# A change to a kernel

A Trainium2 kernel in Tile for eight cores. Each change is traced through the code before it is run; then its result is given, and at the end why.

## The inputs

From the reference program:

~~~python
kernel_name = 'mk_prb_d2_jaxref_r4_7aa8d6'
~~~

The reference program's inputs, by name, type and shape, before any split over the cores:

~~~text
L0_attn_x: bfloat16 [2, 2048, 256]
L0_attn_w_qkv: bfloat16 [256, 768]
L0_attn_w_out: bfloat16 [256, 256]
L0_ffn_w1: bfloat16 [1024, 256]
L0_ffn_b1: bfloat16 [1024]
L0_ffn_w2: bfloat16 [256, 1024]
L0_ffn_b2: bfloat16 [256]
L1_attn_time_mix_k: bfloat16 [256]
L1_attn_time_mix_v: bfloat16 [256]
L1_attn_time_mix_r: bfloat16 [256]
L1_attn_W_k: bfloat16 [256, 256]
L1_attn_W_v: bfloat16 [256, 256]
L1_attn_W_r: bfloat16 [256, 256]
L1_attn_W_o: bfloat16 [256, 256]
L1_attn_time_decay: bfloat16 [256]
L1_attn_time_first: bfloat16 [256]
L1_ffn_router: bfloat16 [256, 8]
L1_ffn_experts_gate: bfloat16 [8, 256, 128]
L1_ffn_experts_up: bfloat16 [8, 256, 128]
L1_ffn_experts_down: bfloat16 [8, 128, 256]
L1_ffn_shared_gate: bfloat16 [256, 256]
L1_ffn_shared_up: bfloat16 [256, 256]
L1_ffn_shared_down: bfloat16 [256, 256]
~~~

## The kernel

This version passes the check below. Parts that the changes do not touch are left out, as marked.

~~~python
import numpy as np
import ml_dtypes
import concourse.bass as bass
import concourse.tile as tile
from concourse import mybir
F32 = mybir.dt.float32
BF = mybir.dt.bfloat16
I32 = mybir.dt.int32
ALU = mybir.AluOpType
ACTF = mybir.ActivationFunctionType
P = 128
NCH = 4
CH = 512
BLK = 128
HB = BLK + 1
SL = 130
GROUPS = [list(range(8))]
NEG = -1.0e30
ONES = float(np.array([1.0, 1.0], ml_dtypes.bfloat16).view(np.float32)[0])
def input_shard_spec():
    return {"L0_attn_x": ("core_a", None, None)}
def _tables():
    T, D = 2048, 16
    inv = 1.0 / (10000.0 ** (np.arange(0, D, 2, dtype=np.float32) / np.float32(D)))
    fr = np.outer(np.arange(T, dtype=np.float32), inv.astype(np.float32)).astype(np.float32)
    cos, sin = np.cos(fr).T, np.sin(fr).T
    c16 = np.repeat(cos, 2, axis=0)
    s16 = np.repeat(sin, 2, axis=0).copy()
    s16[0::2] *= -1.0
    tq = np.tile(np.concatenate([c16, s16], 0), (4, 1))
    tc_ = np.tile(c16, (8, 1))
    ts_ = np.tile(s16, (8, 1))
    return [np.ascontiguousarray(a).astype(ml_dtypes.bfloat16) for a in (tq, tc_, ts_)]
class CountedPE:
    def __init__(self, eng):
        self.eng, self.cols = eng, 0.0
    def matmul(self, out, lhsT, rhs, **kw):
        part = lhsT.partition_size() / 128.0 if out.partition_size() > 32 else 0.25
        self.cols += part * out.free_size()
        return self.eng.matmul(out, lhsT=lhsT, rhs=rhs, **kw)
    def transpose(self, out, src, ident):
        self.cols += out.free_size()
        return self.eng.transpose(out, src, ident)
def kernel(tc, ins, outs):
    nc = tc.nc
    out = outs[0]
    V, S, G, SY = nc.vector, nc.scalar, nc.gpsimd, nc.sync
    PE = CountedPE(nc.tensor)
# ... lines 49 to 62 left out
    with ctx:
        cp = ctx.enter_context(tc.sbuf_pool(name="const", bufs=1))
        wk = ctx.enter_context(tc.sbuf_pool(name="work", bufs=2))
        pp = ctx.enter_context(tc.sbuf_pool(name="probs", bufs=5))
        ps_s = ctx.enter_context(tc.psum_pool(name="ps_s", bufs=2))
        ps_pv = ctx.enter_context(tc.psum_pool(name="ps_pv", bufs=1))
        ps_mm = ctx.enter_context(tc.psum_pool(name="ps_mm", bufs=3))
        def mm_tile():
            return ps_mm.tile([P, 512], F32, name="mm")
        def tr_tile():
            t = ps_mm.tile([P, 1024], BF, name="trp", tag="mm")
            return t
        ET = mybir.EngineType
        ctx.enter_context(tc.manual_schedule(engines={ET.PE, ET.Activation, ET.DVE, ET.Pool, ET.SP}))
        def after(inst, dep):
            tc.add_manual_dep(inst.ins if hasattr(inst, "ins") else inst, (dep.ins if hasattr(dep, "ins") else dep).name,
                              mybir.DependencyInfo(mybir.DependencyClass.Sync, mybir.DependencyReason.DATA), reason="order")
        xo = cp.tile([P, 4, 256], BF, name="xo")
        for c in range(4):
            (SY if c == 0 else G).dma_start(out=xo[:, c, :], in_=x[bass.ds(j * BLK + CH * c, BLK), :])
        cst = cp.tile([P, 3 * P], BF, name="cst")
        SY.dma_start(out=cst[:], in_=cst_d[:, :])
        ident, causal, onesm = cst[:, 0:P], cst[:, P:2 * P], cst[:, 2 * P:3 * P]
        wqkv = ins["L0_attn_w_qkv"]
        wraw = cp.tile([P, 2, 3, 64], BF, name="wraw")
        for s in range(3):
            S.dma_start(out=wraw[:, :, s, :], in_=wqkv.rearrange("(k p) c -> p k c", p=P)[:, :, bass.ds(j * 64 + 256 * s, 64)])
        tq = cp.tile([P, 2048], BF, name="tq")
        tcos = cp.tile([P, 2048], BF, name="tcos")
        tsin = cp.tile([P, 2048], BF, name="tsin")
        def rope_load(c):
            for d, t in ((tq_d, tq), (tc_d, tcos), (ts_d, tsin)):
                SY.dma_start(out=t[:, CH * c:CH * (c + 1)], in_=d[:, CH * c:CH * (c + 1)])
        rope_load(0)
        w1n = cp.tile([P, 8, 256], BF, name="w1n")
        def mid_loads(dep):
            after(SY.dma_start(out=w1n[:], in_=ins["L0_ffn_w1"].rearrange("(n p) d -> p n d", p=P)), dep)
            rope_load(1)
        w2n = cp.tile([P, 2, 1024], BF, name="w2n")
        xh = cp.tile([4, 256], BF, name="xh")
        hm = cp.tile([P, 4], F32, name="hm")
        vecb = cp.tile([P, 24], BF, name="vecb")
        vec = cp.tile([P, 24], F32, name="vec")
        wn = cp.tile([P, 4, 2, 256], BF, name="wn")
        wout = cp.tile([P, 4, 256], BF, name="wout")
        gate = cp.tile([P, 2, 8, P], BF, name="gate")
        up = cp.tile([P, 2, 8, P], BF, name="up")
        down = cp.tile([P, 8, 256], BF, name="down")
        sgu = cp.tile([P, 2, 2, 256], BF, name="sgu")
        sdown = cp.tile([P, 2, 256], BF, name="sdown")
        rout = cp.tile([P, 2, 8], BF, name="rout")
        rout32 = cp.tile([P, 2, 8], F32, name="rout32")
# ... lines 115 to 117 left out
        def mid2_loads(dep):
            after(SY.dma_start(out=w2n[:], in_=ins["L0_ffn_w2"].rearrange("(n p) d -> p n d", p=P)), dep)
            SY.dma_start(out=vecb[:, 0:8], in_=ins["L0_ffn_b1"].rearrange("(n p) -> p n", p=P))
            for i, n in enumerate(("L0_ffn_b2", "L1_attn_time_mix_k", "L1_attn_time_mix_v", "L1_attn_time_mix_r",
                                   "L1_attn_time_decay", "L1_attn_time_first")):
                SY.dma_start(out=vecb[:, 8 + 2 * i:10 + 2 * i], in_=ins[n].rearrange("(n p) -> p n", p=P))
            for i, n in enumerate(("W_k", "W_v", "W_r", "W_o")):
                SY.dma_start(out=wn[:, i, :, :], in_=ins["L1_attn_" + n].rearrange("(n p) d -> p n d", p=P))
            SY.dma_start(out=xh[0:1, :], in_=x[bass.ds((j * BLK + 2047) % 2048, 1), :])
            for c in range(1, 4):
                SY.dma_start(out=xh[c:c + 1, :], in_=x[bass.ds(j * BLK + (CH * c - 1), 1), :])
            for hh in range(4):
                SY.dma_start(out=wout[32 * hh:32 * hh + 16, :, :],
                             in_=ins["L0_attn_w_out"].rearrange("(g r) c -> r g c", r=64)[16 * hh:16 * hh + 16, :, :])
            rope_load(2)
        def late_loads(dep):
            after(SY.dma_start(out=hm[:], in_=hm_d[bass.ds(pid, 1), :, :].rearrange("a p f -> (a p) f")), dep)
            SY.dma_start(out=rout[:], in_=ins["L1_ffn_router"].rearrange("(k p) e -> p k e", p=P))
            for t, n in ((gate, "experts_gate"), (up, "experts_up")):
                for k in range(2):
                    SY.dma_start(out=t[:, k, :, :], in_=ins["L1_ffn_" + n][:, k * P:(k + 1) * P, :].rearrange("e p d -> p e d"))
            SY.dma_start(out=down[:], in_=ins["L1_ffn_experts_down"].rearrange("e p d -> p e d"))
            for i, n in enumerate(("shared_gate", "shared_up")):
                SY.dma_start(out=sgu[:, i, :, :], in_=ins["L1_ffn_" + n].rearrange("(k p) d -> p k d", p=P))
            SY.dma_start(out=sdown[:], in_=ins["L1_ffn_shared_down"].rearrange("(k p) d -> p k d", p=P))
            rope_load(3)
        def rsqrt(vin, shape, pool, nm):
            y = pool.tile(shape, F32, name=nm + "y")
            V.tensor_scalar(y[:], vin, 1e-5, None, op0=ALU.add)
            G.tensor_tensor(y[:], y[:], neg_half[:], op=ALU.pow)
            return y
        wqk = cp.tile([P, 2, 3, 4, 32], BF, name="wqk")
        def wqk_prep():
            for k in range(2):
                q4 = wraw[:, k, 0, :].rearrange("p (h d) -> p h d", d=16)
                k4 = wraw[:, k, 1, :].rearrange("p (h d) -> p h d", d=16)
                for dst, lo, src, sw in ((0, 0, q4, 0), (0, 16, q4, 1), (1, 0, k4, 0), (1, 16, k4, 0), (2, 0, k4, 1), (2, 16, k4, 1)):
                    o = wqk[:, k, dst, :, lo:lo + 16]
                    if sw:
                        G.tensor_copy(o[:, :, 0:16:2], src[:, :, 1:16:2])
                        V.tensor_copy(o[:, :, 1:16:2], src[:, :, 0:16:2])
                    else:
                        (V if lo == 0 else G).tensor_copy(o, src)
        qT = cp.tile([P, 2048], BF, name="qT")
        kTz = [cp.tile([P, 2048], BF, name=f"kT{i}") for i in range(2)]
        half_mask = cp.tile([P, 2], F32, name="half_mask")
        head_ones = cp.tile([P, 4], BF, name="head_ones")
        nrm = cp.tile([P, 4], F32, name="nrm")
        obuf = cp.tile([P, 4 * CH], BF, name="obuf")
        vv = cp.tile([P, 16, 4, 32], BF, name="vv")
        xs = [cp.tile([P, 2, P], BF, name=f"xs{c}") for c in range(4)]
        xg = [cp.tile([P, 8, 2, P], BF, name=f"xg{c}") for c in range(4)]
        xlast = cp.tile([P, 40, 2], BF, name="xlast")
        eps = cp.tile([P, 1], F32, name="eps")
        V.memset(eps[:], 1e-5)
        neg_half = cp.tile([P, 2], F32, name="neg_half")
        V.memset(neg_half[:], -0.5)
        def ownln(c0, c1, between=None):
            n_ = c1 - c0
            st = wk.tile([P, n_, 6], F32, name=f"st{c0}", bufs=1)
            mv = wk.tile([P, n_, 2], F32, name=f"mv{c0}", bufs=1)
# ... lines 179 to 182 left out
            rs = wk.tile([P, n_], F32, name=f"rs{c0}", bufs=1)
# ... lines 184 to 187 left out
            xn = wk.tile([P, n_, 256], BF, name=f"xn{c0}", bufs=1)
            for n in range(n_):
                V.tensor_scalar(xn[:, n, :], xo[:, c0 + n, :], mv[:, n, 0:1], rs[:, n:n + 1], op0=ALU.subtract, op1=ALU.mult)
            for n in range(n_):
                tp = tr_tile()
                for m in range(2):
                    PE.transpose(tp[:, m * P:(m + 1) * P], xn[:, n, m * P:(m + 1) * P], ident)
                last = S.copy(xs[c0 + n][:], tp[:, 0:256].rearrange("p (m t) -> p m t", m=2))
            return last
        def xgather(c):
            with tc.collective(replica_groups=GROUPS, shared_outs=[xg[c][:]], sems=1) as cc:
                (sem,) = cc.sems
                inc = cc.remote_dma_broadcast_einops(xg[c][:], xs[c][:], remote_sem=sem, repeat="R p k t -> S p R k t")
                cc.wait_inc(sem, inc, acquire=[xg[c][:]])
        def xlast_copy(c):
            return G.tensor_copy(xlast[:, 8 + 8 * c:16 + 8 * c, :], xg[c][:, :, :, P - 1])
        def prep(c):
            tcols = slice(CH * c, CH * (c + 1))
            def xr(k):
                return xg[c][:, bass.ds(grp * 4, 4), k, :]
            def proj(w):
                pt = mm_tile()
                for k in range(2):
                    PE.matmul(pt[:], lhsT=wqk[:, k, w, :, :].rearrange("p h d -> p (h d)"), rhs=xr(k), start=(k == 0), stop=(k == 1))
                return pt
            V.tensor_tensor(qT[:, tcols], proj(0)[:], tq[:, tcols], op=ALU.mult)
            sqq = wk.tile([P, 2, CH], BF, name="sqq", bufs=1)
            G.tensor_tensor(sqq[:, 0, :], qT[:, tcols], qT[:, tcols], op=ALU.mult)
            yield 1
            ka = wk.tile([P, CH], BF, name="ka", bufs=1)
            V.tensor_tensor(ka[:], proj(1)[:], tcos[:, tcols], op=ALU.mult)
            yield 1
            kb = wk.tile([P, CH], BF, name="kb", bufs=1)
            V.tensor_tensor(kb[:], proj(2)[:], tsin[:, tcols], op=ALU.mult)
            V.tensor_tensor(ka[:], ka[:], kb[:], op=ALU.add)
            G.tensor_tensor(sqq[:, 1, :], ka[:], ka[:], op=ALU.mult)
            for i in range(2):
                V.tensor_scalar(kTz[i][:, tcols], ka[:], half_mask[:, i:i + 1], None, op0=ALU.mult)
            yield 1
            pv = mm_tile()
            for n in range(4):
                for k in range(2):
                    PE.matmul(pv[:, n * 64:(n + 1) * 64], lhsT=xg[c][:, bass.ds(grp * 4 + n, 1), k, :].rearrange("p a t -> p (a t)"), rhs=wraw[:, k, 2, :],
                              start=(k == 0), stop=(k == 1))
            V.tensor_copy(vv[:, 4 * c:4 * c + 4, :, 0:16], pv[:, 0:256].rearrange("p (n h d) -> p n h d", n=4, h=4))
            yield 1
            for i in range(2):
                for n in range(4):
                    PE.matmul(pv[:, 256 + 16 * i + 4 * n:260 + 16 * i + 4 * n], lhsT=sqq[:, i, n * P:(n + 1) * P], rhs=head_ones[:],
                              start=True, stop=True, skip_group_check=True)
            V.tensor_reduce(nrm[:, c:c + 1], pv[:, 256:288], axis=mybir.AxisListType.X, op=ALU.max)
            yield 1
        osend = [cp.tile([P, 8, SL], BF, name=f"osend{i}") for i in range(2)]
        ohalo = cp.tile([P, 1], BF, name="ohalo")
        V.memset(ohalo[:], 0.0)
        recvs = [cp.tile([P, 8, SL], BF, name=f"recv{i}") for i in range(3)]
        pvts = {}
        def qk(c, kb, hp):
            r = kb - 4 * c
            qs = 128 * r if r > 0 else 0
            n = 512 - qs
            sc = ps_s.tile([P, 2, 512], F32, name="sc")
            for h2 in range(2):
                rows = slice(64 * h2, 64 * h2 + 64)
                PE.matmul(sc[:, h2, 0:n], lhsT=kTz[hp][rows, kb * P:(kb + 1) * P],
                          rhs=qT[rows, CH * c + qs:CH * (c + 1)], start=True, stop=(r < 0), skip_group_check=True)
            if r >= 0:
                for h2 in range(2):
                    PE.matmul(sc[:, h2, 0:P], lhsT=ident, rhs=causal, start=False, stop=True, skip_group_check=True)
            pr = pp.tile([P, 2, 512], BF, name="pr")
            S.activation(pr[:, :, 0:n], sc[:, :, 0:n], ACTF.Exp, scale=0.25)
            return pr
        def pv_mm(c, kb, prs):
            r = kb - 4 * c
            qs = 128 * r if r > 0 else 0
            n = 512 - qs
            if kb == 0:
                pvts[c] = ps_pv.tile([P, 512], F32, name="pvt")
            pvt = pvts[c]
            for hp in range(2):
                for h2 in range(2):
                    h = hp + 2 * h2
                    PE.matmul(pvt[32 * h:32 * h + 32, qs:512], lhsT=vv[:, kb, h, :], rhs=prs[hp][:, h2, 0:n],
                              start=(kb == 0), stop=(kb == 4 * c + 3), skip_group_check=True)
        safe = {}
        def normalise(pvt, dst):
            ot = wk.tile([P, 16, 32], F32, name="ot", bufs=1)
            V.transpose(ot[:].rearrange("p b r -> p (b r)"), pvt[:])
            rc = wk.tile([P, 16], F32, name="rc")
            V.reciprocal(rc[:], ot[:, :, 16])
            yield 1
            V.tensor_tensor(on[:, :, 0:16], ot[:, :, 0:16], rc[:].unsqueeze(2).to_broadcast([P, 16, 16]), op=ALU.mult)
            V.transpose(dst, on[:].rearrange("p b r -> p (b r)"))
        def norm(c):
            slot = CH * (c % 2)
            yield from normalise(pvts[c], obuf[:, slot:slot + CH])
            yield 1
            os_ = osend[c % 2]
            own = os_[:, bass.ds(grp * 4, 4), :]
            off = slot if c < 2 else safe["flag"] * (2 * CH) + slot
            ob = obuf[:, slot:slot + CH] if c < 2 else obuf[:, bass.ds(off, CH)]
            V.tensor_copy(own[:, :, 1:HB], ob.rearrange("p (s t) -> p s t", s=4))
            V.tensor_copy(own[:, 1:4, 0:1], ob.rearrange("p (s t) -> p s t", s=4)[:, 0:3, P - 1:P])
            V.tensor_copy(own[:, 0:1, 0:1], ohalo[:].unsqueeze(1))
            V.tensor_copy(ohalo[:], obuf[:, slot + 511:slot + 512] if c < 2 else obuf[:, bass.ds(off + 511, 1)])
            rv = recvs[c % 3]
            with tc.collective(replica_groups=GROUPS, shared_outs=[rv[:]], sems=1) as cc:
                (sem,) = cc.sems
                inc = cc.remote_dma_broadcast_einops(rv[:], os_[:], remote_sem=sem, rearrange="R p S t -> S p R t")
                cc.wait_inc(sem, inc, acquire=[rv[:]])
            yield 1
        def guard_flag():
            ind = wk.tile([P, 1], BF, name="ind", bufs=1)
            mx = wk.tile([P, 1], F32, name="gmx", bufs=1)
            V.tensor_reduce(mx[:], nrm[:], axis=mybir.AxisListType.X, op=ALU.max)
            V.tensor_scalar(ind[:], mx[:], 240.0, None, op0=ALU.is_gt)
            pt = mm_tile()
            PE.matmul(pt[0:1, 0:1], lhsT=ind[:], rhs=head_sum[:], start=True, stop=True)
            fl = wk.tile([1, 1], I32, name="fl", bufs=1)
            V.tensor_scalar(fl[:], pt[0:1, 0:1], 1.0, None, op0=ALU.min)
            safe["flag"] = nc.values_load(fl[0:1, 0:1], engines=[ET.PE, ET.Activation, ET.DVE, ET.Pool, ET.SP], min_val=0, max_val=1)
        def safe_attention():
            pr = xg[0][:].rearrange("p a k t -> p (a k t)")
            prT = xg[1][:].rearrange("p a k t -> p (a k) t")
            for c in range(4):
                pvt = ps_pv.tile([P, 512], F32, name="pvt")
                for qb in range(4):
                    g = 4 * c + qb
                    nk = g + 1
                    for h in range(4):
                        hp, rows = h % 2, slice(64 * (h // 2), 64 * (h // 2) + 64)
                        tiles = []
                        for s in range((nk + 3) // 4):
                            if s % 2 == 0:
                                tiles.append(ps_s.tile([P, 2, 512], F32, name="sc"))
                            n = min(512, nk * P - 512 * s)
                            last = s == (nk - 1) // 4
                            PE.matmul(tiles[-1][:, s % 2, 0:n], lhsT=qT[rows, g * P:(g + 1) * P], rhs=kTz[hp][rows, 512 * s:512 * s + n],
                                      start=True, stop=not last, skip_group_check=True)
                            if last:
                                PE.matmul(tiles[-1][:, s % 2, n - P:n], lhsT=causal, rhs=ident, start=False, stop=True, skip_group_check=True)
                        m = wk.tile([P, 4], F32, name="rowmax")
                        flat = []
                        for i, t in enumerate(tiles):
                            flat.append(t[:].rearrange("p b n -> p (b n)")[:, 0:min(1024, nk * P - 1024 * i)])
                            V.tensor_reduce(m[:, i:i + 1], flat[-1], axis=mybir.AxisListType.X, op=ALU.max)
                        if len(tiles) == 2:
                            V.tensor_tensor(m[:, 0:1], m[:, 0:1], m[:, 1:2], op=ALU.max)
                        V.tensor_scalar(m[:, 2:3], m[:, 0:1], -0.25, None, op0=ALU.mult)
                        for i, f in enumerate(flat):
                            S.activation(pr[:, 1024 * i:1024 * i + f.free_size()], f, ACTF.Exp, scale=0.25, bias=m[:, 2:3])
                        for b0 in range(0, nk, 8):
                            tp = tr_tile()
                            nb = min(8, nk - b0)
                            for b in range(nb):
                                PE.transpose(tp[:, b * P:(b + 1) * P], pr[:, (b0 + b) * P:(b0 + b + 1) * P], ident)
                            V.tensor_copy(prT[:, b0:b0 + nb, :].rearrange("p a t -> p (a t)"), tp[:, 0:nb * P])
                        for kb in range(nk):
                            PE.matmul(pvt[32 * h:32 * h + 32, qb * P:(qb + 1) * P], lhsT=vv[:, kb, h, :], rhs=prT[:, kb, :],
                                      start=(kb == 0), stop=(kb == nk - 1), skip_group_check=True)
                for _ in normalise(pvt, obuf[:, CH * c:CH * (c + 1)]):
                    pass
        def guard():
            with tc.If(safe["flag"] > 0):
                safe_attention()
        w1T = cp.tile([P, 2, 1024], BF, name="w1T")
        w2T = cp.tile([P, 8, 256], BF, name="w2T")
        hg = wk.tile([P, 8, 2, 2 * HB], BF, name="hg", bufs=1)
        al1 = cp.tile([P, 8], F32, name="al1")
        wAB = cp.tile([P, 3, 2, 2, 256], BF, name="wAB")
        woT = cp.tile([P, 2, 256], BF, name="woT")
        woc = cp.tile([P, 4, 256], BF, name="woc")
        fb = cp.tile([P, 2, 4, HB], F32, name="fb")
        fbc = cp.tile([P, 2, 4, HB], F32, name="fbc")
        wdec_rep = cp.tile([P, 2, P], F32, name="wdec_rep")
        w128 = cp.tile([P, 2, 4], F32, name="w128")
        wcum = cp.tile([P, 2, P], F32, name="wcum")
        uwc = cp.tile([P, 8], F32, name="uwc")
        on = cp.tile([P, 16, 32], BF, name="on")
        al2 = cp.tile([P, 2], F32, name="al2")
        om = cp.tile([P, 6], F32, name="om")
        rsum = cp.tile([P, 4], F32, name="rsum")
        fbb = cp.tile([P, 2, 4, HB], BF, name="fbb")
        def memsets():
# ... lines 372 to 376 left out
            G.memset(xlast[:, 0:8, :], 0.0)
            G.memset(head_ones[:], 0.0)
            for h in range(4):
                G.memset(head_ones[32 * h:32 * h + 32, h:h + 1], 1.0)
            for i in range(2):
                for h in range(4):
                    G.memset(half_mask[32 * h:32 * h + 32, i:i + 1], float(h % 2 == i))
            G.memset(on[:, :, 16:32], 0.0)
        def memsets2():
            dep = G.memset(zz[:], 0.0)
            G.memset(pcar[:], NEG)
            G.memset(qcar[:], 0.0)
            for i in range(2):
                G.memset(qls[i][:, :, 0:1], 0.0)
                G.memset(qas[i][:, :, 0:1], 1.0)
            return dep
        sg1, sg2 = hg[:].rearrange("p m h t -> p (m h t)")[:, 0:2048].rearrange("p (n d) -> p n d", n=8), w2n
        def abs_mean(dst, src, n, step, size):
            for i in range(0, n, step):
                V.tensor_reduce(dst[:, i:i + step], src[:, i:i + step, :], axis=mybir.AxisListType.X, op=ALU.add, apply_absolute_value=True)
                yield 1
            G.tensor_scalar(dst[:], dst[:], 1.0 / size, None, op0=ALU.mult)
        def wprep():
            for m in range(2):
                tp = tr_tile()
                for n in range(8):
                    PE.transpose(tp[:, n * P:(n + 1) * P], sg1[:, n, m * P:(m + 1) * P], ident)
                V.tensor_copy(w1T[:, m, :], tp[:])
                yield 1
            yield from abs_mean(al2, w2n, 2, 1, 1024)
            S.activation(sg2[:], w2n[:], ACTF.Sign)
            yield 1
            for n in range(2):
                tp = tr_tile()
                for kk in range(8):
                    PE.transpose(tp[:, kk * P:(kk + 1) * P], sg2[:, n, kk * P:(kk + 1) * P], ident)
                V.tensor_copy(w2T[:, :, n * P:(n + 1) * P], tp[:].rearrange("p (k d) -> p k d", k=8))
                yield 1
        def wprep2():
            consts()
            yield 1
            for i in range(4):
                tp = tr_tile()
                for m in range(2):
                    for n in range(2):
                        PE.transpose(tp[:, m * 256 + n * P:m * 256 + (n + 1) * P], wn[:, i, n, m * P:(m + 1) * P], ident)
                for m in range(2):
                    src = tp[:, m * 256:(m + 1) * 256]
                    if i == 3:
                        V.tensor_scalar(woT[:, m, :], src, 0.5 / (1.0 + 1e-9), None, op0=ALU.mult)
                    else:
                        V.tensor_scalar(wAB[:, i, 0, m, :], src, mixv[i][:, m:m + 1], None, op0=ALU.mult)
                        V.tensor_scalar(wAB[:, i, 1, m, :], src, om[:, 2 * i + m:2 * i + m + 1], None, op0=ALU.mult)
                yield 1
            for g in range(0, 4, 2):
                V.tensor_reduce(rsum[:, g:g + 2], wout[:, g:g + 2, :], axis=mybir.AxisListType.X, op=ALU.add)
                yield 1
            V.tensor_scalar(rsum[:], rsum[:], 1.0 / 256, None, op0=ALU.mult)
            for g in range(4):
                V.tensor_scalar(woc[:, g, :], wout[:, g, :], rsum[:, g:g + 1], None, op0=ALU.subtract)
            for m in range(2):
                V.tensor_tensor_scan(wcum[:, m, :], wdec_rep[:, m, :], zz[:], 0.0, op0=ALU.add, op1=ALU.add)
            G.tensor_copy(rout32[:], rout[:])
            G.tensor_scalar(sdown[:], sdown[:], 0.5, None, op0=ALU.mult)
            yield 1
        def consts():
            G.tensor_copy(vec[:, 0:20], vecb[:, 0:20])
            for m in range(2):
                G.tensor_scalar(wdec_rep[:, m, :], zz[:], wdec[:, m:m + 1], None, op0=ALU.add)
            G.tensor_scalar(w128[:], wdec_rep[:, :, 0:4], 128.0, None, op0=ALU.mult)
            uw = wk.tile([P, 2], F32, name="uw", bufs=1)
            G.tensor_tensor(uw[:], wdec, ufirst, op=ALU.add)
            G.tensor_scalar(uwc[:, 0:2], uw[:], 30.0, None, op0=ALU.add)
            G.tensor_scalar(uwc[:, 2:4], uw[:], -30.0, None, op0=ALU.add)
            G.tensor_scalar(uwc[:, 4:6], uw[:], -0.5, None, op0=ALU.mult)
            G.tensor_scalar(uwc[:, 6:8], wdec, -1.0, None, op0=ALU.mult)
            G.tensor_scalar(om[:], vec[:, 10:16], -1.0, 1.0, op0=ALU.mult, op1=ALU.add)
        def ffn_in():
            for c in range(4):
                G.tensor_copy(xno[:, :, c, 1:HB], xs[c][:])
                G.tensor_copy(xno[:, :, c, 0:1], xlast[:, bass.ds(grp * 4 + (j + 3) % 4 + (j + 3) // 4 * 8 + 8 * c, 1), :].rearrange("p a k -> p k a"))
            yield 1
            for m in range(2):
                tp = tr_tile()
                for c in range(4):
                    PE.transpose(tp[:, c * P:(c + 1) * P], xo[:, c, m * P:(m + 1) * P], ident)
                PE.transpose(tp[:, 512:516], xh[:, m * P:(m + 1) * P], ident[0:4, 0:4])
                V.tensor_copy(xoT[:, m, :, 1:HB], tp[:, 0:512].rearrange("p (c t) -> p c t", c=4))
                V.tensor_copy(xoT[:, m, :, 0:1], tp[:, 512:516].unsqueeze(2))
                yield 1
        xno = wk.tile([P, 2, 4, HB], BF, name="xno", bufs=1)
        xoT = wk.tile([P, 2, 4, HB], BF, name="xoT", bufs=1)
        def ffn_hidden(m):
            if True:
                ph = ps_s.tile([P, 2, 512], F32, name="sc")
                for half in range(2):
                    for k in range(2):
                        PE.matmul(ph[:, half, 0:2 * HB], lhsT=w1T[:, k, m * P:(m + 1) * P],
                                  rhs=xno[:, k, 2 * half:2 * half + 2, :].rearrange("p c t -> p (c t)"), start=(k == 0), stop=(k == 1))
                S.activation(hg[:, m, :, :], ph[:, :, 0:2 * HB], ACTF.Gelu, bias=b1[:, m:m + 1], scale=al1[:, m:m + 1])
        def ffn_out():
            for half in range(2):
                for n in range(2):
                    pf = mm_tile()
                    for k in range(8):
                        PE.matmul(pf[:, 0:2 * HB], lhsT=w2T[:, k, n * P:(n + 1) * P], rhs=hg[:, k, half, :], start=(k == 0), stop=(k == 7))
                    V.scalar_tensor_tensor(fb[:, n, 2 * half:2 * half + 2, :].rearrange("p c t -> p (c t)"), pf[:, 0:2 * HB], al2[:, n:n + 1],
                                           xoT[:, n, 2 * half:2 * half + 2, :].rearrange("p c t -> p (c t)"), op0=ALU.mult, op1=ALU.add)
                    V.tensor_scalar(fbb[:, n, 2 * half:2 * half + 2, :].rearrange("p c t -> p (c t)"), fb[:, n, 2 * half:2 * half + 2, :].rearrange("p c t -> p (c t)"),
                                    b2[:, n:n + 1], None, op0=ALU.add)
                    yield 1
                pm = mm_tile()
                for n in range(2):
                    PE.matmul(pm[:, 0:2 * HB], lhsT=onesm, rhs=fbb[:, n, 2 * half:2 * half + 2, :].rearrange("p c t -> p (c t)"), start=(n == 0), stop=(n == 1))
                for n in range(2):
                    V.scalar_tensor_tensor(fbc[:, n, 2 * half:2 * half + 2, :].rearrange("p c t -> p (c t)"),
                                           fb[:, n, 2 * half:2 * half + 2, :].rearrange("p c t -> p (c t)"), b2[:, n:n + 1], pm[:, 0:2 * HB],
                                           op0=ALU.add, op1=ALU.subtract)
                yield 1
        pcar = cp.tile([P, 2, 1], F32, name="pcar")
        qcar = cp.tile([P, 2, 1], F32, name="qcar")
        zz = cp.tile([P, P], F32, name="zz")
        qls = [cp.tile([P, 2, P + 1], F32, name=f"ql{i}") for i in range(2)]
        qas = [cp.tile([P, 2, P + 1], F32, name=f"qa{i}") for i in range(2)]
        def exchange(src, shape, nm):
            dst = wk.tile([P, 8] + shape, F32, name=nm)
            with tc.collective(replica_groups=GROUPS, shared_outs=[dst[:]], sems=1) as cc:
                (sem,) = cc.sems
                inc = cc.remote_dma_broadcast_einops(dst[:], src[:], remote_sem=sem, repeat="R p f -> S p R f")
                cc.wait_inc(sem, inc, acquire=[dst[:]])
            return dst
        def piece(c):
# ... lines 509 to 511 left out
            E = V if tail else G
            def mm_tile():
                return ps_s.tile([P, 2, 512], F32, name="sc")[:, 0, :] if tail else ps_mm.tile([P, 512], F32, name="mm")[:]
# ... lines 515 to 519 left out
            xc = wk.tile([P, 2, HB], F32, name="xc")
            V.tensor_tensor(xc[:], pa.rearrange("p (n t) -> p n t", n=2)[:, :, 0:HB], fbc[:, :, c, :], op=ALU.add)
            sq = wk.tile([P, 2, HB], BF, name="sq")
# ... lines 523 to 530 left out
            rsh = wk.tile([P, 2], BF, name="rsh")
# ... lines 532 to 538 left out
            xb = wk.tile([P, 2, HB], BF, name="xn1b")
# ... lines 540 to 544 left out
            xnf = wk.tile([P, 2, P], F32, name="xn1f")
# ... lines 546 to 548 left out
            for i in range(3):
# ... lines 550 to 561 left out
                if i == 1:
                    kv = wk.tile([P, 2, 2, P], F32, name="kv")
                    V.tensor_copy(kv[:].rearrange("p a e t -> p (a e t)"), pkv)
                    kk, v_ = kv[:, 0], kv[:, 1]
                    pl = wk.tile([P, 2, P + 1], F32, name="pl")
                    for m in range(2):
                        V.tensor_tensor_scan(pl[:, m, 1:], wdec_rep[:, m, :], kk[:, m, :], NEG, op0=ALU.add, op1=ALU.max)
                    pe_ = wk.tile([P, 2], F32, name="pend")
# ... lines 570 to 574 left out
            rt = wk.tile([P, 2, P], F32, name="rt")
            S.activation(rt[:], pr3[:, 0:256].rearrange("p (e t) -> p e t", e=2), ACTF.Tanh, scale=0.5)
            lg = wk.tile([P, 8], F32, name="lg")
            V.tensor_copy(lg[:], pr3[:, 256:264])
            kw = wk.tile([P, 2, P], F32, name="kw", bufs=1)
            for m in range(2):
                V.tensor_scalar(kw[:, m, :], kk[:, m, :], uwc[:, 6 + m:7 + m], None, op0=ALU.add)
            acts = wk.tile([P, 10, P], BF, name="acts")
            def gu(g, which):
                units = list(range(4 * g, min(4 * g + 4, 10)))
                pt = mm_tile()
                for ui, u in enumerate(units):
                    for k in range(2):
                        lt = (gate, up)[which][:, k, u, :] if u < 8 else sgu[:, which, k, (u - 8) * P:(u - 7) * P]
                        PE.matmul(pt[:, ui * P:(ui + 1) * P], lhsT=lt, rhs=xb[:, k, 1:HB], start=(k == 0), stop=(k == 1))
                return pt
            def gate_act(g, pg):
                w = 512 if g < 2 else 256
                th = wk.tile([P, 512], BF, name="th")
                S.activation(th[:, 0:w], pg[:, 0:w], ACTF.Tanh, scale=0.5)
                s1 = wk.tile([P, 512], BF, name="s1")
                V.scalar_tensor_tensor(s1[:, 0:w], th[:, 0:w], 1.0, pg[:, 0:w], op0=ALU.add, op1=ALU.mult)
                return s1
            def up_act(g, s1, pu):
                w = 512 if g < 2 else 256
                units = list(range(4 * g, min(4 * g + 4, 10)))
                V.tensor_tensor(acts[:, units[0]:units[0] + len(units), :].rearrange("p e t -> p (e t)"), s1[:, 0:w], pu[:, 0:w], op=ALU.mult)
            yield 1
            t8 = wk.tile([P, 8], F32, name="t8")
            V.max(t8[:], lg[:])
            nm = wk.tile([P, 1], F32, name="nm")
# ... lines 606 to 608 left out
            ex = wk.tile([P, 8], F32, name="ex")
            sm = wk.tile([P, 1], F32, name="sm")
# ... lines 611 to 614 left out
            chain = wk.tile([P, 2, 5], F32, name="pchain")
# ... lines 616 to 621 left out
            d2 = wk.tile([P, 2, P], F32, name="d2", bufs=1)
            V.tensor_tensor(d2[:], pl[:, :, 0:P], kw[:], op=ALU.subtract)
            ee = wk.tile([P, 3, 2, P], F32, name="ee")
# ... lines 625 to 639 left out
            snv = wk.tile([P, 2, P], F32, name="snv", bufs=1)
# ... lines 641 to 644 left out
            qe = wk.tile([P, 4], F32, name="qe")
# ... lines 646 to 653 left out
            gg = wk.tile([P, 2, P], F32, name="gg")
            E.tensor_tensor(gg[:], ql[:, :, 0:P], v_, op=ALU.subtract)
            if tail:
                V.scalar_tensor_tensor(gg[:], th1, 1.0, gg[:], op0=ALU.add, op1=ALU.mult)
                V.scalar_tensor_tensor(gg[:], gg[:], 0.5, v_, op0=ALU.mult, op1=ALU.add)
                V.scalar_tensor_tensor(gg[:], rt[:], 1.0, gg[:], op0=ALU.add, op1=ALU.mult)
            else:
                G.tensor_scalar(th1, th1, 1.0, 0.5, op0=ALU.add, op1=ALU.mult)
                G.tensor_scalar(rt[:], rt[:], 1.0, None, op0=ALU.add)
# ... lines 663 to 668 left out
            cf = wk.tile([P, 8], F32, name="cf")
            V.scalar_tensor_tensor(cf[:], lg[:], t8[:, 1:2], ex[:], op0=ALU.is_ge, op1=ALU.mult)
            cfb = wk.tile([P, 8], BF, name="cfb")
            V.tensor_scalar(cfb[:], cf[:], sm[:], 0.5, op0=ALU.mult, op1=ALU.mult)
            hh = wk.tile([P, 2, P], F32, name="hh")
            if tail:
                V.scalar_tensor_tensor(hh[:], th1, 1.0, qa[:, :, 0:P], op0=ALU.add, op1=ALU.mult)
                V.scalar_tensor_tensor(hh[:], rt[:], 1.0, hh[:], op0=ALU.add, op1=ALU.mult)
            else:
                G.tensor_tensor(hh[:], th1, qa[:, :, 0:P], op=ALU.mult)
                G.tensor_tensor(hh[:], hh[:], rt[:], op=ALU.mult)
# ... lines 680 to 682 left out
            for hf in range(2):
                pc = mm_tile()
                for e4 in range(4):
                    e = hf * 4 + e4
                    PE.matmul(pc[:, e4 * P:(e4 + 1) * P], lhsT=cfb[:, e:e + 1].to_broadcast([P, P]), rhs=ident, start=True, stop=True)
                V.tensor_tensor(acts[:, 4 * hf:4 * hf + 4, :].rearrange("p e t -> p (e t)"), acts[:, 4 * hf:4 * hf + 4, :].rearrange("p e t -> p (e t)"), pc, op=ALU.mult)
                if hf == 0:
                    up_act(2, s1, pu)
                yield (1, "Q") if hf else 1
            qch = wk.tile([P, 2, 5], F32, name="qch")
            V.tensor_copy(qch[:, :, 0:1], qcar[:])
            for m in range(2):
                V.tensor_tensor_scan(qch[:, m, 1:5], qall[:, bass.ds(grp * 4, 4), m], qall[:, bass.ds(grp * 4, 4), 2 + m], qch[:, m, 0:1],
                                     op0=ALU.mult, op1=ALU.add)
            qi = wk.tile([P, 2, 1], F32, name="qi")
            V.tensor_scalar(qi[:], qch[:, :, bass.ds(j, 1)], 0.5 if tail else 1.0, None, op0=ALU.mult)
            y = wk.tile([P, 2, P], BF, name="y")
            for m in range(2):
# ... lines 701 to 703 left out
            yield 1
            po = mm_tile()
            for r in range(4):
                PE.matmul(po[:, 0:256], lhsT=own[r][:, 1:HB], rhs=wout[:, r, :], start=(r == 0), stop=False, skip_group_check=True)
            for k in range(2):
                PE.matmul(po[:, k * P:(k + 1) * P], lhsT=fbb[:, k, c, 1:HB], rhs=ident, start=False, stop=False, skip_group_check=True)
            yield 1
            for e in range(8):
                PE.matmul(po[:, 0:256], lhsT=acts[:, e, :], rhs=down[:, e, :], start=False, stop=False, skip_group_check=True)
                if e == 3:
                    yield 1
            yield 1
            for k in range(2):
                PE.matmul(po[:, 0:256], lhsT=acts[:, 8 + k, :], rhs=sdown[:, k, :], start=False, stop=False, skip_group_check=True)
            for k in range(2):
                PE.matmul(po[:, 0:256], lhsT=y[:, k, :], rhs=woT[:, k, :], start=False, stop=(k == 1), skip_group_check=True)
            fo = wk.tile([P, 256], BF, name="fo")
            V.tensor_copy(fo[:], po[:, 0:256])
            fall = wk.tile([P, 8, 256], BF, name="fall", bufs=1)
            with tc.collective(replica_groups=GROUPS, shared_outs=[fall[:]], sems=1) as cc:
                (sem,) = cc.sems
                inc = cc.remote_dma_broadcast_einops(fall[:], fo[:], remote_sem=sem, repeat="R p f -> S p R f")
                cc.wait_inc(sem, inc, acquire=[fall[:]])
            marks[c].add("E")
            for b in range(2):
                SY.dma_start(out=out[b, CH * c:CH * (c + 1), :].rearrange("(r p) f -> p r f", p=P), in_=fall[:, 4 * b:4 * b + 4, :])
            yield 1
        def run(*gens):
            for g in gens:
                for _ in g:
                    pass
        head_sum = cp.tile([P, 1], BF, name="head_sum")
        V.memset(head_sum[:], 1.0)
        wz = cp.tile([P, 512], BF, name="wz")
        V.memset(wz[:], 0.0)
        pwz = ps_pv.tile([P, 512], F32, name="pvt")
        def warm(n):
            for _ in range(n):
                PE.matmul(pwz[:], lhsT=wz[:, 0:P], rhs=wz[:], start=True, stop=True, skip_group_check=True)
# ... lines 743 to 746 left out
        xgather(0)
        warm(9)
        ownln(1, 4, wqk_prep)
        xgather(1)
        mid2_loads(memsets2())
        S.activation(sg1, w1n[:], ACTF.Sign)
        run(prep(0))
        HALF = 1.0
        marks = [set() for _ in range(4)]
        pcs = []
        clock = [0.0]
        active = []
        class Filler:
            def __init__(self, gen, chunk=None, after=None):
                self.gen, self.chunk, self.at, self.need, self.done, self.after = gen, chunk, clock[0], None, False, after
            def ready(self):
                if self.after is not None:
                    if not self.after.done:
                        return False
                    self.after, self.at = None, clock[0] + 3.0
                if self.at > clock[0] + 1e-6:
                    return False
                if self.chunk is not None and self.chunk >= 2 and "E" not in marks[self.chunk - 2]:
                    return False
                return self.need is None or self.chunk == 0 or self.need in marks[self.chunk - 1]
            def step(self):
                try:
                    d = next(self.gen)
                    d, self.need = d if isinstance(d, tuple) else (d, None)
                    self.at = clock[0] + d
                except StopIteration:
                    self.done = True
                    if self in active:
                        active.remove(self)
        def add(gen, chunk=None, after=None, front=False):
            f = Filler(gen, chunk, after)
            active.insert(0, f) if front else active.append(f)
            return f
        def pump(n=1):
            got = 0
            while got < n:
                for f in active:
                    if f.ready():
                        f.step()
                        if not f.done:
                            got += 1
                        break
                else:
                    return got
            return got
        def drain(fillers):
            for f in fillers:
                while not f.done:
                    f.step()
        def keep_busy():
            PE.cols = min(PE.cols - 850, 300)
            while PE.cols < -100.0:
                n = min(512, int(-PE.cols) // 64 * 64 + 64)
                PE.matmul(ps_mm.tile([P, 512], F32, name="mm")[:, 0:n], lhsT=wz[:, 0:P], rhs=wz[:, 0:n], start=True, stop=True, skip_group_check=True)
        prev = None
        must = {}
        for c in range(4):
            if c == 0:
                must[0] = add(prep(1))
                fal = add(abs_mean(al1, w1n, 8, 4, 256))
                fw = add(wprep())
            elif c == 1:
                fi = add(ffn_in())
                fi.at = clock[0] + 4.0
                w2 = add(wprep2())
                must[1] = add(prep(2))
                must[1].at = clock[0] + 4.0
                must[2] = add(prep(3))
                must[2].at = clock[0] + 6.0
            for kb in range(4 * c + 4):
                if (c, kb) == (1, 4):
                    drain([fal, fi, fw])
                    for m in range(8):
                        ffn_hidden(m)
                        clock[0] += HALF
                        pump(1)
                    fo_ = add(ffn_out(), front=True)
                prs = [qk(c, kb, 0)]
                clock[0] += HALF
                pump(1)
                keep_busy()
                prs.append(qk(c, kb, 1))
                if prev is not None:
                    pv_mm(*prev)
                    if prev[0] != c:
                        if c == 1:
                            xgather(2)
                            xgather(3)
                        nf = add(norm(c - 1), front=True)
                        nf.step()
                        if c == 1:
                            nf.step()
                            active.remove(nf)
                            nf0 = nf
                        if c == 2:
                            guard_flag()
                            nf.step()
                            guard()
                            drain([nf0, nf, fo_])
                            pcs.append(add(piece(0), 0))
                        if c >= 2:
                            pcs.append(add(piece(c - 1), c - 1, nf))
                if (c, kb) == (1, 1):
                    for i in range(4):
                        dep = xlast_copy(i)
                    late_loads(dep)
                prev = (c, kb, prs)
                clock[0] += HALF
                pump(2)
                keep_busy()
            if c in must:
                drain([must[c]])
            if c == 1:
                drain([w2, must[2]])
        pv_mm(*prev)
        run(norm(3))
        while "E" not in marks[1]:
            clock[0] += HALF
            pump(1)
        pcs.append(add(piece(3), 3, front=True))
        while active:
            clock[0] += HALF
            pump(1)
~~~

## The check

Each version is built for the chip and then run in the instruction-level simulator with its race detector on. The run must end, and the outputs must be finite and agree with the reference within bounds. A version can fail by a data race, a semaphore race, a deadlock, NaN or inf, wrong values, a read of memory that it has not written, or a refusal by the build. The simulator fills memory that was never written with NaN and refuses most reads of bytes that still belong to an earlier tile. Tile gives a tile its slot at its first write; tiles of one tag take their slots in the order in which the code first writes them, while other ready work may be reordered; a deadlock over slots is found when the kernel is built.

## Change 1, to the kernel above

~~~diff
--- before.py
+++ after.py
@@ -163,7 +163,7 @@
         half_mask = cp.tile([P, 2], F32, name="half_mask")
         head_ones = cp.tile([P, 4], BF, name="head_ones")
         nrm = cp.tile([P, 4], F32, name="nrm")
-        obuf = cp.tile([P, 4 * CH], BF, name="obuf")
+        obuf = cp.tile([P, 3 * CH], BF, name="obuf")
         vv = cp.tile([P, 16, 4, 32], BF, name="vv")
         xs = [cp.tile([P, 2, P], BF, name=f"xs{c}") for c in range(4)]
         xg = [cp.tile([P, 8, 2, P], BF, name=f"xg{c}") for c in range(4)]
@@ -211,8 +211,6 @@
                     PE.matmul(pt[:], lhsT=wqk[:, k, w, :, :].rearrange("p h d -> p (h d)"), rhs=xr(k), start=(k == 0), stop=(k == 1))
                 return pt
             V.tensor_tensor(qT[:, tcols], proj(0)[:], tq[:, tcols], op=ALU.mult)
-            sqq = wk.tile([P, 2, CH], BF, name="sqq", bufs=1)
-            G.tensor_tensor(sqq[:, 0, :], qT[:, tcols], qT[:, tcols], op=ALU.mult)
             yield 1
             ka = wk.tile([P, CH], BF, name="ka", bufs=1)
             V.tensor_tensor(ka[:], proj(1)[:], tcos[:, tcols], op=ALU.mult)
@@ -220,7 +218,6 @@
             kb = wk.tile([P, CH], BF, name="kb", bufs=1)
             V.tensor_tensor(kb[:], proj(2)[:], tsin[:, tcols], op=ALU.mult)
             V.tensor_tensor(ka[:], ka[:], kb[:], op=ALU.add)
-            G.tensor_tensor(sqq[:, 1, :], ka[:], ka[:], op=ALU.mult)
             for i in range(2):
                 V.tensor_scalar(kTz[i][:, tcols], ka[:], half_mask[:, i:i + 1], None, op0=ALU.mult)
             yield 1
@@ -231,11 +228,16 @@
                               start=(k == 0), stop=(k == 1))
             V.tensor_copy(vv[:, 4 * c:4 * c + 4, :, 0:16], pv[:, 0:256].rearrange("p (n h d) -> p n h d", n=4, h=4))
             yield 1
+            sqq = wk.tile([P, 2, CH], BF, name="sqq", bufs=1)
+            V.tensor_tensor(sqq[:, 0, :], qT[:, tcols], qT[:, tcols], op=ALU.mult)
+            V.tensor_tensor(sqq[:, 1, :], ka[:], ka[:], op=ALU.mult)
+            yield 1
+            pv = mm_tile()
             for i in range(2):
                 for n in range(4):
-                    PE.matmul(pv[:, 256 + 16 * i + 4 * n:260 + 16 * i + 4 * n], lhsT=sqq[:, i, n * P:(n + 1) * P], rhs=head_ones[:],
+                    PE.matmul(pv[:, 16 * i + 4 * n:16 * i + 4 * n + 4], lhsT=sqq[:, i, n * P:(n + 1) * P], rhs=head_ones[:],
                               start=True, stop=True, skip_group_check=True)
-            V.tensor_reduce(nrm[:, c:c + 1], pv[:, 256:288], axis=mybir.AxisListType.X, op=ALU.max)
+            V.tensor_reduce(nrm[:, c:c + 1], pv[:, 0:32], axis=mybir.AxisListType.X, op=ALU.max)
             yield 1
         osend = [cp.tile([P, 8, SL], BF, name=f"osend{i}") for i in range(2)]
         ohalo = cp.tile([P, 1], BF, name="ohalo")
@@ -284,33 +286,33 @@
             yield 1
             os_ = osend[c % 2]
             own = os_[:, bass.ds(grp * 4, 4), :]
-            off = slot if c < 2 else safe["flag"] * (2 * CH) + slot
-            ob = obuf[:, slot:slot + CH] if c < 2 else obuf[:, bass.ds(off, CH)]
+            off = safe[c // 2] * CH + slot if c % 2 else slot
+            ob = obuf[:, bass.ds(off, CH)] if c % 2 else obuf[:, slot:slot + CH]
             V.tensor_copy(own[:, :, 1:HB], ob.rearrange("p (s t) -> p s t", s=4))
             V.tensor_copy(own[:, 1:4, 0:1], ob.rearrange("p (s t) -> p s t", s=4)[:, 0:3, P - 1:P])
             V.tensor_copy(own[:, 0:1, 0:1], ohalo[:].unsqueeze(1))
-            V.tensor_copy(ohalo[:], obuf[:, slot + 511:slot + 512] if c < 2 else obuf[:, bass.ds(off + 511, 1)])
+            V.tensor_copy(ohalo[:], obuf[:, bass.ds(off + 511, 1)] if c % 2 else obuf[:, slot + 511:slot + 512])
             rv = recvs[c % 3]
             with tc.collective(replica_groups=GROUPS, shared_outs=[rv[:]], sems=1) as cc:
                 (sem,) = cc.sems
                 inc = cc.remote_dma_broadcast_einops(rv[:], os_[:], remote_sem=sem, rearrange="R p S t -> S p R t")
                 cc.wait_inc(sem, inc, acquire=[rv[:]])
             yield 1
-        def guard_flag():
-            ind = wk.tile([P, 1], BF, name="ind", bufs=1)
-            mx = wk.tile([P, 1], F32, name="gmx", bufs=1)
-            V.tensor_reduce(mx[:], nrm[:], axis=mybir.AxisListType.X, op=ALU.max)
+        def guard_flag(pair):
+            ind = wk.tile([P, 1], BF, name="ind")
+            mx = wk.tile([P, 1], F32, name="gmx")
+            V.tensor_reduce(mx[:], nrm[:, 0:2 * pair + 2], axis=mybir.AxisListType.X, op=ALU.max)
             V.tensor_scalar(ind[:], mx[:], 240.0, None, op0=ALU.is_gt)
             pt = mm_tile()
             PE.matmul(pt[0:1, 0:1], lhsT=ind[:], rhs=head_sum[:], start=True, stop=True)
-            fl = wk.tile([1, 1], I32, name="fl", bufs=1)
+            fl = wk.tile([1, 1], I32, name="fl")
             V.tensor_scalar(fl[:], pt[0:1, 0:1], 1.0, None, op0=ALU.min)
-            safe["flag"] = nc.values_load(fl[0:1, 0:1], engines=[ET.PE, ET.Activation, ET.DVE, ET.Pool, ET.SP], min_val=0, max_val=1)
-        def safe_attention():
+            safe[pair] = nc.values_load(fl[0:1, 0:1], engines=[ET.PE, ET.Activation, ET.DVE], min_val=0, max_val=1)
+        def safe_attention(pair):
             pr = xg[0][:].rearrange("p a k t -> p (a k t)")
             prT = xg[1][:].rearrange("p a k t -> p (a k) t")
-            for c in range(4):
-                pvt = ps_pv.tile([P, 512], F32, name="pvt")
+            for c in (2 * pair, 2 * pair + 1):
+                pvt = ps_pv.tile([P, 512], F32, name="pvt") if pair else mm_tile()
                 for qb in range(4):
                     g = 4 * c + qb
                     nk = g + 1
@@ -336,20 +338,18 @@
                         V.tensor_scalar(m[:, 2:3], m[:, 0:1], -0.25, None, op0=ALU.mult)
                         for i, f in enumerate(flat):
                             S.activation(pr[:, 1024 * i:1024 * i + f.free_size()], f, ACTF.Exp, scale=0.25, bias=m[:, 2:3])
-                        for b0 in range(0, nk, 8):
-                            tp = tr_tile()
-                            nb = min(8, nk - b0)
-                            for b in range(nb):
-                                PE.transpose(tp[:, b * P:(b + 1) * P], pr[:, (b0 + b) * P:(b0 + b + 1) * P], ident)
-                            V.tensor_copy(prT[:, b0:b0 + nb, :].rearrange("p a t -> p (a t)"), tp[:, 0:nb * P])
+                        tp = ps_s.tile([P, 2, 1024], BF, name="trs", tag="sc")[:].rearrange("p b n -> p (b n)")
+                        for b in range(nk):
+                            PE.transpose(tp[:, b * P:(b + 1) * P], pr[:, b * P:(b + 1) * P], ident)
+                        V.tensor_copy(prT[:, 0:nk, :].rearrange("p a t -> p (a t)"), tp[:, 0:nk * P])
                         for kb in range(nk):
                             PE.matmul(pvt[32 * h:32 * h + 32, qb * P:(qb + 1) * P], lhsT=vv[:, kb, h, :], rhs=prT[:, kb, :],
                                       start=(kb == 0), stop=(kb == nk - 1), skip_group_check=True)
-                for _ in normalise(pvt, obuf[:, CH * c:CH * (c + 1)]):
+                for _ in normalise(pvt, obuf[:, 2 * CH:3 * CH] if c % 2 else obuf[:, 0:CH]):
                     pass
-        def guard():
-            with tc.If(safe["flag"] > 0):
-                safe_attention()
+        def guard(pair):
+            with tc.If(safe[pair] > 0, preferred_fallthrough_block=False):
+                safe_attention(pair)
         w1T = cp.tile([P, 2, 1024], BF, name="w1T")
         w2T = cp.tile([P, 8, 256], BF, name="w2T")
         hg = wk.tile([P, 8, 2, 2 * HB], BF, name="hg", bufs=1)
@@ -750,7 +750,9 @@
         xgather(1)
         mid2_loads(memsets2())
         S.activation(sg1, w1n[:], ACTF.Sign)
-        run(prep(0))
+        p0 = prep(0)
+        for _ in range(4):
+            next(p0)
         HALF = 1.0
         marks = [set() for _ in range(4)]
         pcs = []
@@ -804,28 +806,33 @@
                 n = min(512, int(-PE.cols) // 64 * 64 + 64)
                 PE.matmul(ps_mm.tile([P, 512], F32, name="mm")[:, 0:n], lhsT=wz[:, 0:P], rhs=wz[:, 0:n], start=True, stop=True, skip_group_check=True)
         prev = None
-        must = {}
         for c in range(4):
             if c == 0:
-                must[0] = add(prep(1))
+                pf, p1 = add(p0), add(prep(1))
                 fal = add(abs_mean(al1, w1n, 8, 4, 256))
                 fw = add(wprep())
+                must = [pf, p1]
             elif c == 1:
                 fi = add(ffn_in())
                 fi.at = clock[0] + 4.0
                 w2 = add(wprep2())
-                must[1] = add(prep(2))
-                must[1].at = clock[0] + 4.0
-                must[2] = add(prep(3))
-                must[2].at = clock[0] + 6.0
+                must = [add(prep(2)), w2]
+                must[0].at = clock[0] + 4.0
+            elif c == 2:
+                must = [add(prep(3))]
+            else:
+                must = []
             for kb in range(4 * c + 4):
                 if (c, kb) == (1, 4):
                     drain([fal, fi, fw])
+                    guard(0)
+                    active.insert(0, nf)
                     for m in range(8):
                         ffn_hidden(m)
                         clock[0] += HALF
                         pump(1)
                     fo_ = add(ffn_out(), front=True)
+                    pcs.append(add(piece(0), 0, fo_))
                 prs = [qk(c, kb, 0)]
                 clock[0] += HALF
                 pump(1)
@@ -842,13 +849,10 @@
                         if c == 1:
                             nf.step()
                             active.remove(nf)
-                            nf0 = nf
-                        if c == 2:
-                            guard_flag()
+                            guard_flag(0)
+                        if c == 3:
                             nf.step()
-                            guard()
-                            drain([nf0, nf, fo_])
-                            pcs.append(add(piece(0), 0))
+                            guard(1)
                         if c >= 2:
                             pcs.append(add(piece(c - 1), c - 1, nf))
                 if (c, kb) == (1, 1):
@@ -859,10 +863,9 @@
                 clock[0] += HALF
                 pump(2)
                 keep_busy()
-            if c in must:
-                drain([must[c]])
-            if c == 1:
-                drain([w2, must[2]])
+            drain(must)
+            if c == 2:
+                guard_flag(1)
         pv_mm(*prev)
         run(norm(3))
         while "E" not in marks[1]:
~~~

### Trace

1. Hunks in order.
 - `obuf` shrinks from 4 * CH to 3 * CH columns.
 - `prep` drops two GpSimd squarings, makes them on VectorE after the `vv` copy, gains a yield, and takes a second `mm` tile for `nrm` (columns 0:32).
 - `norm` picks a dynamic offset for odd chunks only.
 - `guard_flag`, `safe_attention` and `guard` take a pair; `fl` is loaded on three engines; pair 0's `pvt` moves to tag `mm`; transposes move to tag `sc`; odd safe results go to columns 1024:1536.
 - `prep(0)` becomes a filler after four steps.
 - The main loop moves guards, drains and `piece(0)`.

2. Does `obuf` stay in bounds? `slot` is 0 or 512. For odd chunks `off` is 512 + 512 * flag, so 512 or 1024; `off + 511` reaches 1535 of 1536. `min_val=0, max_val=1` bounds it. Safe writes go to 0:512 (even) and 1024:1536 (odd). With flag 0 the dynamic read falls on 512:1024, which `normalise(pvts[c], obuf[:, slot:slot + CH])` wrote. No unwritten byte is read.

3. An even chunk is overwritten in place, so its guard must lie between normalisation and copy. `norm(0)` at (1,0): the first `nf.step()` stops inside `normalise`, the second at the yield before `os_`. It is removed from `active`; `guard(0)` follows at (1,4); `active.insert(0, nf)` resumes it. `norm(2)` at (3,0) gets two steps, then `guard(1)`. Both orders hold. Columns 1024:1536 of pair 0 are read by `norm(1)` early in c=2, long before `guard(1)` rewrites them at (3,0).

4. `prep` buffers with `bufs=1`. `ka` is now read in step 5. `p0` stops after step 4; `pf` is first in `active` and takes step 5 in the first pump, before `p1` reaches its `ka` write in step 2. `sqq` is written in step 5 and read in step 6; `pf` takes 6 one clock later, `p1` is only near step 2. `prep(2)` and `prep(3)` start only after the former ones are drained. `head_ones` is still filled by the printed `memsets` lines.

5. Both `pv` tiles are opened and read within one step, so no `mm` slot stays held over a yield there. The `nrm` matmuls use `start=True` with disjoint four-column outputs and no later accumulation; clearing of bits over the bank, as the Trainium skill's PSUM page states it, leaves data alone. Columns 0:32 are all written: 16 * 1 + 4 * 3 + 4 = 32.

6. Flags. `guard_flag(0)` reads `nrm[:, 0:2]` at (1,0); `drain(must)` after c=0 finished `pf` and `p1`. `guard_flag(1)` reads 0:4 after `prep(3)` is drained. `safe[0]` and `safe[1]` exist before `norm(1)`, `norm(3)` and the guards use them.

7. Do three engines suffice for the flag? `safe_attention` issues PE, V and S only; `normalise` is V only; the dynamic slices in `norm` are V copies. No printed G or SY instruction uses the register.

8. PSUM in the safe path. `sc` has two slots of two banks, `pvt` one bank, `mm` three: eight. `trs` is 2 * 1024 * 2 = 4096 bytes, two banks, enough for nk = 16. With two `sc` tiles live (nk > 8), `trs` waits for the first tile's release, which needs only reductions and `S.activation`, all earlier in code; no cycle. Each transpose is 256 bytes and stays in one bank. At `guard(0)`, `pvts[1]` holds the `ps_pv` slot, and `mm_tile()` avoids it; at `guard(1)`, `pvts[2]` has been read and `pv_mm(3,0)` has not begun.

9. Scratch `xg[0]`, `xg[1]`: `prep(0)` and `prep(1)` are drained after c=0, `xlast_copy` runs at (1,1), `guard(0)` at (1,4). Later preps read `xg[2]`, `xg[3]`. Nothing printed reads the overwritten data.

10. `piece(0)` now waits for `fo_`. With T the clock when `fo_` is added, its steps fall at T+1, 2, 3, 4, 5, 6, 7, so it ends at T+7 and `piece(0)` starts at T+10 or a little later, in (2,0) or (2,1). `w2` and `late_loads` precede that. `norm(0)` finishes in the eight `ffn_hidden` pumps, so `recvs[0]` is filled.

11. Before `norm(3)` rewrites `recvs[0]`, `piece(0)` must have issued its `own[r]` matmuls. c=3 ends at T+64, leaving about fifty clocks, with `piece(0)` placed ahead of the later pieces. The printed yields fit well; some lines are left out.

12. How far does `piece(1)` trail? `norm(1)` ends at T+12, so `piece(1)` starts at T+15 or later, three or more clocks behind; before the change the lag was about three. `kw` has `bufs=1`, is written before a plain `yield 1`, and `d2` reads it after. An ungated `piece(1)` close enough behind would write `kw` before `piece(0)`'s `d2` in VectorE order, a slot cycle. The `need` marks exist to hold a later chunk behind an earlier one, and `pcar` calls for such a gate ahead of `pchain`; its place is in left-out lines. This stays open and cannot be asserted.

13. Shared carries `qcar`: `yield (1, "Q") if hf else 1` holds `piece(1)` until chunk 0 sets its mark, so closeness does not change the order there. `piece(2)` and `piece(3)` keep their "E" gates.

14. Forecast: every changed access traced on printed lines closes. The riskiest new access is the in-place safe write to `obuf[:, 0:CH]`, closed by the two `nf.step()` calls and `active.remove(nf)` ahead of `guard(0)`. The remaining doubt is a deadlock over `kw` should `piece(1)` run close behind `piece(0)`, which rests on unseen gates. A pass is the likelier result.

Verdict before the run: it passes the check (chance of passing: 60 in 100).

### Result

The version passed the check.

## Why change 1 passed

A near version deadlocked:

~~~text
concourse.bass_interp.DeadlockException: Deadlock detected!
Tile trp_2168 (needed by I-2153, BassTileConditionalBlock from kernel.py::353) is waiting for a slot of tag 'mm' of pool 'ps_mm' (bufs=3); only 1 of that tag's slots is held (by mm_2098), but this control-flow block can't start until as many are free as its body uses.
If the tiles on a line above must be live at the same time, raise bufs= for their tag or give some of them another tag.
Core 0, ins I-3528, InstTensorCopy from kernel.py::291 deadlocked waiting for instruction I-2768, InstStreamTranspose from kernel.py::282 to complete in instruction I-3528
[cut]
~~~

From that version to this one:

~~~diff
--- before.py
+++ after.py
@@ -313,5 +313,5 @@
             prT = xg[1][:].rearrange("p a k t -> p (a k) t")
             for c in (2 * pair, 2 * pair + 1):
-                pvt = ps_mm.tile([P, 512], F32, name="mm")
+                pvt = ps_pv.tile([P, 512], F32, name="pvt") if pair else mm_tile()
                 for qb in range(4):
                     g = 4 * c + qb
@@ -339,10 +339,8 @@
                         for i, f in enumerate(flat):
                             S.activation(pr[:, 1024 * i:1024 * i + f.free_size()], f, ACTF.Exp, scale=0.25, bias=m[:, 2:3])
-                        for b0 in range(0, nk, 8):
-                            tp = tr_tile()
-                            nb = min(8, nk - b0)
-                            for b in range(nb):
-                                PE.transpose(tp[:, b * P:(b + 1) * P], pr[:, (b0 + b) * P:(b0 + b + 1) * P], ident)
-                            V.tensor_copy(prT[:, b0:b0 + nb, :].rearrange("p a t -> p (a t)"), tp[:, 0:nb * P])
+                        tp = ps_s.tile([P, 2, 1024], BF, name="trs", tag="sc")[:].rearrange("p b n -> p (b n)")
+                        for b in range(nk):
+                            PE.transpose(tp[:, b * P:(b + 1) * P], pr[:, b * P:(b + 1) * P], ident)
+                        V.tensor_copy(prT[:, 0:nk, :].rearrange("p a t -> p (a t)"), tp[:, 0:nk * P])
                         for kb in range(nk):
                             PE.matmul(pvt[32 * h:32 * h + 32, qb * P:(qb + 1) * P], lhsT=vv[:, kb, h, :], rhs=prT[:, kb, :],
~~~

The likeliest break was the second guard's need for PSUM slots. The message gives the deciding rule: a control-flow block "can't start until as many are free as its body uses". In the near version `pvt` and each `tr_tile()` took tag 'mm' (bufs=3). One slot was held outside, by mm_2098, so two were free and the block still waited: its body counted all three.

The block is likely `guard(1)`. The blocked InstTensorCopy fits the copy in `norm(2)`, which reads the `obuf` columns that the block's InstStreamTranspose writes. The holder is likely `piece(0)` or `piece(1)`, both started by (3,0), with an `mm_tile()` result kept over a yield. Its later reader is issued after the block, so the slot cannot come free first. The message names the held tile, but neither the pair nor the generator that holds it.

This version removes 'mm' from the second block: `ps_pv.tile([P, 512], F32, name="pvt") if pair` and `name="trs", tag="sc"`. Pair 0 still uses `mm_tile()`, for `pvt` only, and at `guard(0)` no printed filler keeps an 'mm' tile over a yield. The `pvt` slot is free at `guard(1)`: `pvts[2]` has been normalised and `pv_mm(3, 0, ...)` comes later. The `sc` tiles before the block are read by `S.activation` calls already issued.

On a chip. No chip run of this version is shown, and a pass in the simulator leaves that open.

The trace in hindsight. Step 8 decided it: it kept `pvt` off the held `ps_pv` slot at `guard(0)`, found that slot free at `guard(1)`, and found no cycle through `trs`. It weighed cycles inside the block and the held `ps_pv` slot, but not the rule that the block needs its slots before it starts, nor an 'mm' tile that an unfinished piece may hold at `guard(1)`. Step 5 supplied half of that for `guard(0)`: "no `mm` slot stays held over a yield there".

Step 12 rested on left-out lines for the gate ahead of `pchain`, and step 11 on an incomplete count of yields. The pass settles both: the build found no `kw` cycle, and `recvs[0]` was not rewritten too early. Whether the safe arm ran with flag 1 is not shown.

To carry over. When a conditional body is placed among interleaved generators, count the slots of each tag its body uses, leaving out those already held by tiles it uses, and the tiles that unfinished generators hold at that point, since by the message the block needs that count free before it starts.
